# A change to a kernel

A Trainium2 kernel in raw Bass. Each change is traced through the code before it is run; then its result is given, and at the end why.

## The inputs

From the reference program:

~~~python
kernel_name = 'mk_macaron_d1_jaxref_r8_44c463'
~~~

The reference program's inputs, by name, type and shape:

~~~text
L0_attn_x: float32 [8, 256, 128]
L0_attn_w_qkv: float32 [3072, 128]
L0_attn_w_fproj: float32 [64, 32]
L0_attn_b_fproj: float32 [64]
L0_attn_w_out: float32 [128, 1024]
L0_attn_b_out: float32 [128]
L0_ffn_wg: float32 [64, 128]
L0_ffn_shared_w1: float32 [768, 128]
L0_ffn_shared_w2: float32 [128, 384]
L0_ffn_expert_w1: float32 [64, 768, 128]
L0_ffn_expert_w2: float32 [64, 128, 384]
~~~

## The kernel

This version passes the check below. Parts that the changes do not touch are left out, as marked.

~~~python
from contextlib import ExitStack
import numpy as np
import concourse.bass as bass
from concourse import mybir
F32 = mybir.dt.float32
BF16 = mybir.dt.bfloat16
I32 = mybir.dt.int32
U32 = mybir.dt.uint32
ALU = mybir.AluOpType
ACT = mybir.ActivationFunctionType
AX = mybir.AxisListType
P = 128
BATCH, SEQ, DIM = 8, 256, 128
TOKENS = BATCH * SEQ
TILES = TOKENS // P
TPB = SEQ // P
HEADS, DH, FREQS = 16, 64, 16
INNER = HEADS * DH
PAIRS = HEADS // 2
SCALE = DH ** -0.5
EXPERTS, TOPK, FFN, CAPACITY = 64, 8, 384, 160
# ... lines 22 to 25 left out
GE = 4
GT = GE * CAPACITY // P
GW = GE * CAPACITY
STEP_GROUPS = 2
STEP_EXPERTS = STEP_GROUPS * GE
STEPS = EXPERTS // STEP_EXPERTS
# ... lines 32 to 37 stand in the diff
EPS_F32 = float(np.finfo(np.float32).eps)
# ... lines 39 to 45 stand in the diff
        def sb(name, shape, dt=F32):
            return ctx.enter_context(nc.sbuf_tensor(f"{tag}_{name}", shape, dt))
        def sem(name):
            return ctx.enter_context(nc.semaphore(f"{tag}_{name}"))
# ... lines 50 to 56 stand in the diff
        xn_stored = sem("xn_stored")
        with ExitStack() as rctx:
            def rsb(name, shape, dt=F32):
                return rctx.enter_context(nc.sbuf_tensor(f"{tag}_{name}", shape, dt))
            def rsem(name):
                return rctx.enter_context(nc.semaphore(f"{tag}_{name}"))
            xn = rsb("xn", [P, TILES, DIM])
            xnT = rsb("xnT", [P, TOKENS])
            sq = half_shared
            st = rsb("st", [P, 4, TILES])
            pexp = rsb("pexp", [P, TILES])
# ... lines 68 to 95 left out
            dv = rsem("dv")
            sqd = rsem("sqd")
            rstd = rsem("rstd")
            exped = rsem("exped")
            tps = rsem("tps")
# ... lines 101 to 112 left out
            LOGB, RANKB, TRB, HB, OB, INVB = 0, 0, 2, 2, 6, 7
# ... lines 114 to 117 left out
            with nc.Block() as block:
                @block.sync
                def _(sp):
                    sp.dma_start(shsb[:, :], shw).then_inc(w_in, 16)
                    sp.dma_start(wgsb[:, :], wg).then_inc(w_in, 16)
                    for e in range(STEP_EXPERTS):
                        sp.dma_start(ring[:, e, :], wexp[e]).then_inc(w_landed[e], 16)
                    sp.wait_ge(dv, 6)
                    sp.dma_start(xn_dram.rearrange("(t p) d -> p t d", p=P), xn[:, :, :]).then_inc(xn_stored, 16)
                    y0 = ydram.rearrange("(c p r) d -> c p (r d)", p=P, r=TOPK)
                    for c in range(TILES):
                        sp.dma_start(y0[c], zeros[:, :]).then_inc(zeroed, 16)
                    sp.wait_ge(w_in, 32)
                @block.gpsimd
                def _(pool):
                    nc.gpsimd.memset(pexp[:, :], -0.5).then_inc(pconst, 1)
                    nc.gpsimd.memset(pre[:, :, 0:8, :], 0.0).then_inc(pconst, 1)
                    nc.gpsimd.iota(rowc[:, :, :].rearrange("p t k -> p (t k)"), [[1, TILES * TOPK]], base=0,
                                   channel_multiplier=0, allow_small_or_imprecise_dtypes=True).then_inc(pconst, 1)
                    pool.wait_ge(pconst, 1)
                    pool.wait_ge(dv, 5)
                    nc.gpsimd.tensor_tensor(st[:, 3, :], st[:, 2, :], pexp[:, :], ALU.pow).then_inc(rstd, 1)
                    for c in range(FC * BLOCKS):
                        b, f = c // FC, c % FC
                        pool.wait_ge(sh_c, c + 1)
                        nc.gpsimd.tensor_tensor(hid[:, b % 2, f, :], hid[:, b % 2, f, :], sil[:, c % 2, :],
                                                ALU.mult).then_inc(sh_a, 1)
                @block.vector
                def _(v):
                    n = [0]
                    def step(ins):
                        n[0] += 1
                        ins.then_inc(dv, 1)
                        v.wait_ge(dv, n[0])
                    def bc(ap, m):
                        return ap.unsqueeze(2).to_broadcast([P, TILES, m])
# ... lines 154 to 156 left out
                    v.wait_ge(sqd, 1)
                    step(nc.vector.tensor_reduce(st[:, 1, :], sq[:, :, :], AX.X, ALU.add))
                    step(nc.vector.tensor_scalar(st[:, 2, :], st[:, 1, :], 1.0 / DIM, EPS_LN, ALU.mult, ALU.add))
                    v.wait_ge(rstd, 1)
                    step(nc.vector.tensor_tensor(xn[:, :, :], xn[:, :, :], bc(st[:, 3, :], DIM), ALU.mult))
                    for c in range(BLOCKS):
                        v.wait_ge(tps, c + 1)
                        nc.vector.tensor_copy(xnT[:, c * BLK:(c + 1) * BLK], ps[:, TRB + c, :]).then_inc(tsb, 1)
# ... lines 165 to 172 left out
                    for t in range(TILES):
                        last = nc.vector.max(top[:, t, :], gate[:, t, :])
                    step(last)
                    for t in range(TILES):
                        last = nc.vector.max_index(topi[:, t, :], top[:, t, :], gate[:, t, :])
                    step(last)
                    step(nc.vector.tensor_copy(topf[:, :, :], topi[:, :, :]))
                    for t in range(TILES):
                        last = nc.vector.match_replace(work[:, t, :], top[:, t, :], gate[:, t, :], -1.0)
# ... lines 182 to 196 left out
                    for q in range(QUARTERS):
                        v.wait_ge(topr_in, q + 1)
                        last = nc.vector.tensor_tensor(
# ... lines 200 to 226 left out
                    with v.Fori(0, OT) as i:
                        for h in range(2):
# ... lines 229 to 235 left out
                            nc.vector.tensor_tensor(oh_m[:, h, :, :], iota_c[:, :, :], bk(lo_t[:, 1, :, :], COLS),
                                                    ALU.is_equal).then_inc(dv, 1)
                            v.wait_ge(dv, base + t + 1)
                            nc.vector.tensor_tensor(oh_c[:, h, 0:COLS, :], oh_m[:, h, :, :],
                                                    tokp1[:, :].unsqueeze(1).to_broadcast([P, COLS, TOPK]), ALU.mult)
                            nc.vector.tensor_tensor(oh_c[:, h, COLS:, :], oh_m[:, h, :, :],
                                                    bk(rowc[:, bass.ds(t, 1), :], COLS), ALU.mult).then_inc(oh, 1)
# ... lines 243 to 260 left out
                def _(pe):
                    nc.tensor.matmul(ps[:, INVB, 0:2 * COLS], zeros[:, 0:P // 2].bitcast(BF16),
                                     zeros[:, 0:COLS].bitcast(BF16), start=True, stop=True).then_inc(inv, 2)
                    pe.wait_ge(dv, 6)
                    for t in range(TILES):
                        mm = nc.tensor.transpose(ps[:, TRB + t // 4, (t % 4) * P:(t % 4 + 1) * P], xn[:, t, :],
                                                 ident[:, :])
                        if t % 4 == 3:
                            mm.then_inc(tps, 1)
# ... lines 270 to 276 left out
                    def up(c):
                        b, f, h = c // FC, c % FC, c % 2
                        if c == 0:
                            pe.wait_ge(tsb, BLOCKS)
# ... lines 281 to 322 left out
                def _(act):
                    act.wait_ge(dv, 3)
                    nc.scalar.activation(sq[:, :, :], xn[:, :, :], ACT.Square).then_inc(sqd, 1)
                    act.wait_ge(dv, 8)
                    nc.scalar.activation(gate[:, :, :], work[:, :, :], ACT.Exp).then_inc(exped, 1)
                    def repeat(q):
                        act.wait_ge(dv, 14)
                        nc.scalar.copy(
                            topr[:, :, :, :].rearrange("p t k e -> p (t k) e")[:, q * QC:(q + 1) * QC],
                            topf[:, :, :].rearrange("p t k -> p (t k)")[:, q * QC:(q + 1) * QC].unsqueeze(
                                2).to_broadcast([P, QC, EXPERTS])).then_inc(topr_in, 1)
# ... lines 334 to 337 left out
                    act.wait_ge(dv, 4)
                    for c in range(FC * BLOCKS):
# ... lines 340 to 346 left out
                        nc.scalar.copy(hid[:, b % 2, f, :], ps[:, HB + 2 * (c % 2), :]).then_inc(sh_c, 1)
# ... lines 348 to 352 left out
        with ExitStack() as ectx:
            def esb(name, shape, dt=F32):
                return ectx.enter_context(nc.sbuf_tensor(f"{tag}_{name}", shape, dt))
            def esem(name):
                return ectx.enter_context(nc.semaphore(f"{tag}_{name}"))
# ... lines 358 to 366 left out
            passed = esem("passed")
# ... lines 368 to 380 left out
            XB, HB, OB, GB = 0, 2, 6, 7
            with nc.Block() as block:
                @block.sync
                def _(sp):
                    with sp.Fori(1, STEPS) as i:
                        for e in range(STEP_EXPERTS):
                            sp.wait_ge(ob, STEP_EXPERTS * (i - 1) + e + 1)
                            sp.dma_start(ring[:, e, :], wexp[bass.ds(STEP_EXPERTS * i + e, 1), :, :].rearrange(
                                "e p c -> (e p) c")).then_inc(w_landed[e], 16)
                @block.gpsimd
                def _(pool):
                    def gather(i, g):
# ... lines 393 to 395 left out
                        nc.gpsimd.tensor_copy(tk[:, g, :], take[:, bass.ds(G * GT, GT)]).then_inc(tk_in, 1)
                        pool.wait_ge(tk_in, G + 1)
                        pool.sem_inc(passed, 1)
                        for s in range(GT):
                            nc.gpsimd.indirect_dma_start(
                                xg[:, g, s, :], None, xn_dram, bass.IndirectOffsetOnAxis(tk[:, g, s:s + 1], 0),
                                bounds_check=TOKENS - 1, oob_is_err=False).then_inc(got[g], 16)
                    def scatter(i, g):
# ... lines 404 to 406 left out
                        nc.gpsimd.tensor_copy(pt[:, g, :], put[:, bass.ds(G * GT, GT)]).then_inc(pt_in, 1)
                        pool.wait_ge(pt_in, G + 1)
                        pool.wait_ge(og_s, 2 * G + 2)
                        pool.sem_inc(passed, 1)
# ... lines 411 to 431 left out
                def _(pe):
# ... lines 433 to 472 left out
                    def step(i, first, last):
                        for e in range(STEP_EXPERTS):
                            g, r = e // GE, e % GE
                            if r == 2 and not (last and g == SG - 1):
                                turn_in(*((i, g + 1) if g < SG - 1 else (i + 1, 0)))
                            if e < STEP_EXPERTS - 1:
                                up(i, e + 1)
                            elif not last:
                                up(i + 1, 0)
                            down(i, e)
                            if r in (0, 1) and not (first and g == 0):
                                turn_out(*((i, g - 1) if g else (i - 1, SG - 1)), r)
# ... lines 485 to 494 left out
                def _(act):
# ... lines 496 to 515 left out
                    def step(i, first, last):
                        for e in range(STEP_EXPERTS):
                            g, r = e // GE, e % GE
                            if r == 2 and not (last and g == SG - 1):
                                group_in(*((i, g + 1) if g < SG - 1 else (i + 1, 0)))
                            if e < STEP_EXPERTS - 1:
                                silu(i, e + 1)
                            elif not last:
                                silu(i + 1, 0)
                            if r in (0, 1) and not (first and g == 0):
                                group_out(*((i, g - 1) if g else (i - 1, SG - 1)), r)
# ... lines 527 to 536 left out
                def _(v):
                    nc.vector.tensor_tensor(x[:, :, :], x[:, :, :], half_shared[:, :, :], ALU.add)
                    def product(i, e):
# ... lines 540 to 542 left out
                        nc.vector.tensor_tensor(hid[:, e % 2, :], sil[:, e % 2, :],
                                                ps[:, HB + 2 * (e % 2), 0:FC * CAPACITY], ALU.mult).then_inc(ac, 1)
# ... lines 545 to 551 left out
                    def step(i, first, last):
                        for e in range(STEP_EXPERTS):
                            if e < STEP_EXPERTS - 1:
                                product(i, e + 1)
                            elif not last:
                                product(i + 1, 0)
                            output(i, e)
                    product(0, 0)
                    step(0, True, False)
                    step(1, False, False)
# ... lines 562 to 606 stand in the diff
        def sb(name, shape, dt=F32):
            return ctx.enter_context(nc.sbuf_tensor(f"at_{name}", shape, dt))
        def sem(name):
            return ctx.enter_context(nc.semaphore(f"at_{name}"))
        QKW = 2 * P
        wq_sb = sb("wqkv", [P, PAIRS, 3 * P])
        wo_sb = sb("wout", [P, PAIRS, DIM])
        wf_sb = sb("wf", [2 * FREQS, QKW])
        four_sb = sb("four", [2 * FREQS, SEQ])
        bf_sb = sb("bf", [P, QKW])
        bo_sb = sb("bo", [P, DIM])
# ... lines 618 to 693 stand in the diff
        qT = sb("qT", [P, 2, SEQ])
        kT = sb("kT", [P, 2, 2, SEQ])
        nmax = sb("nmax", [P, 2, 2, TPB])
        rsum = sb("rsum", [P, 2, 2, TPB])
        rinv = sb("rinv", [P, 2, 2, TPB])
        prob = sb("prob", [P, 2, 2, TPB, SEQ])
# ... lines 700 to 705 stand in the diff
        vev, tq = sem("vev"), sem("tq")
        qkev = sem("qkev")
        sc, mx, ex = sem("sc"), sem("mx"), sem("ex")
        rc, pn = sem("rc"), sem("pn")
        pt, pte = sem("pt"), sem("pte")
        pv, oev = sem("pv"), sem("oev")
        op, res, z = sem("op"), sem("res"), sem("z")
        QB, VB, TB, SB, PB, OB = 0, 1, 2, 3, 5, 7
        AHEAD = 3
        def pair(b, p, ahead):
            return (b, p + ahead) if p + ahead < PAIRS else (b + 1, p + ahead - PAIRS)
        def earlier(b, p, back):
# ... lines 718 to 737 stand in the diff
                    pool.wait_ge(fadd, u + 1)
                    nc.gpsimd.tensor_tensor(m1[:, p % 2, :], m1[:, p % 2, :],
                                            fenc[:, :, :].rearrange("p t c -> p (t c)"), ALU.add).then_inc(msum, 1)
                def batch(b, last):
# ... lines 742 to 751 stand in the diff
                batch(0, False)
                with pool.Fori(1, BATCH - 1) as b:
                    batch(b, False)
# ... lines 755 to 761 stand in the diff
                        mm = nc.tensor.matmul(ps[:, QB, t * QKW:(t + 1) * QKW], xs[:, t * P:(t + 1) * P],
# ... lines 763 to 772 stand in the diff
                    after(pe, qkev, u)
                    for half in range(2):
                        for t in range(TPB):
                            mm = nc.tensor.transpose(ps[:, TB, half * SEQ + t * P:half * SEQ + (t + 1) * P],
                                                     m1[:, p % 2, t * QKW + half * P:t * QKW + (half + 1) * P],
                                                     ident[:, :])
# ... lines 779 to 797 left out
                def values(b, p):
                    u = PAIRS * b + p
                    pe.wait_ge(vev, u + 1)
# ... lines 801 to 816 left out
                def batch(b, first, last):
                    for p in range(PAIRS):
                        scores(b, p, 0)
                        scores(b, p, 1)
                        if there(b, p, -1, first, last):
                            turn(*pair(b, p, 1))
                        if there(b, p, 1, first, last):
                            turn_p(*earlier(b, p, 1), 0)
# ... lines 825 to 832 stand in the diff
                            qkv(b + 1, p + AHEAD - PAIRS, xnext)
                        if p == 1 and not first:
                            pe.wait_ge(res, b)
                        if there(b, p, 1, first, last):
# ... lines 837 to 845 stand in the diff
                    batch(b, False, False)
                batch(BATCH - 1, False, True)
                for h in range(2):
                    turn_p(BATCH - 1, PAIRS - 1, h)
                values(BATCH - 1, PAIRS - 1)
                project(BATCH - 1)
            @block.vector
            def _(v):
                def rotate(b, p):
# ... lines 855 to 860 left out
                    nc.vector.tensor_tensor(
                        m2[:, p % 2, :].rearrange("p (h s i) -> p h s i", h=4 * TPB, s=2), q[:, :, ::-1, :],
                        sin[:, :, :].rearrange("p t (h s i) -> p (t h) s i", h=4, s=2), ALU.mult).then_inc(rope, 1)
                def maximum(b, p, h):
                    u = PAIRS * b + p
                    v.wait_ge(sc, 2 * u + h + 1)
                    nc.vector.tensor_reduce(nmax[:, p % 2, h, :], ps[:, SB + h, :].rearrange("p (t k) -> p t k", t=TPB),
                                            AX.X, ALU.max, negate=True).then_inc(mx, 1)
                def normalise(b, p, h):
                    u = PAIRS * b + p
                    v.wait_ge(ex, 2 * u + h + 1)
                    nc.vector.reciprocal(rinv[:, p % 2, h, :], rsum[:, p % 2, h, :]).then_inc(rc, 1)
                    v.wait_ge(rc, 2 * u + h + 1)
                    for t in range(TPB):
# ... lines 875 to 886 stand in the diff
                        maximum(b, p, 0)
                        maximum(b, p, 1)
                        normalise(b, p, 0)
# ... lines 890 to 901 stand in the diff
                def take_v(b, p):
                    u = PAIRS * b + p
                    act.wait_ge(vp, u + 1)
# ... lines 905 to 910 stand in the diff
                    after(act, sc, 2 * (u - 1))
                    nc.scalar.copy(qT[:, p % 2, :], ps[:, TB, 0:SEQ])
                    for h in range(2):
                        r = slice(h * DH, (h + 1) * DH)
                        mm = nc.scalar.copy(kT[r, p % 2, h, :], ps[r, TB, SEQ:])
# ... lines 916 to 925 left out
                def take_p(b, p, h):
# ... lines 927 to 929 left out
                    nc.scalar.copy(pT[:, h, :, :].rearrange("p j q -> p (j q)"), ps[:, PB + h, :]).then_inc(pte, 1)
                def take_o(b, p):
# ... lines 932 to 935 left out
                    nc.scalar.copy(oT[:, p, :], ps[:, OB, 0:SEQ]).then_inc(oev, 1)
                def batch(b, first, last):
                    for p in range(PAIRS):
                        if there(b, p, 2, first, last):
                            take_o(*earlier(b, p, 2))
                        exps(b, p, 0)
                        if there(b, p, -1, first, last):
                            take_qk(*pair(b, p, 1))
# ... lines 944 to 952 stand in the diff
                take_qk(0, 0)
                batch(0, True, False)
                with act.Fori(1, BATCH - 1) as b:
                    batch(b, False, False)
                batch(BATCH - 1, False, True)
# ... lines 958 to 961 left out
def build(nc, t, out):
    with ExitStack() as ctx:
        def sb(name, shape, dt=F32):
            return ctx.enter_context(nc.sbuf_tensor(name, shape, dt))
        ps = ctx.enter_context(nc.psum_tensor("ps", [P, 8, BLK], F32))
        x = sb("x", [P, TILES, DIM])
        ident = sb("ident", [P, P])
# ... lines 969 to 971 left out
        before = sb("before", [P, P], BF16)
# ... lines 973 to 975 left out
        xn_dram = nc.dram_tensor("xn_rows", [TOKENS, DIM], F32, kind="Internal").ap()
        y_dram = [nc.dram_tensor(f"y_rows{i}", [YROWS, DIM], F32, kind="Internal").ap() for i in range(2)]
        x_in = ctx.enter_context(nc.semaphore("x_in"))
        c0 = ctx.enter_context(nc.semaphore("c0"))
        with nc.Block() as block:
            @block.sync
            def _(sp):
                sp.dma_start(x[:, :, :], t["x"].rearrange("(t p) d -> p t d", p=P)).then_inc(x_in, 16)
                sp.wait_ge(x_in, 16)
            @block.vector
            def _(v):
                nc.vector.memset(zeros[:, :], 0.0)
                nc.vector.memset(ones_bf[:, :], 1.0)
            @block.gpsimd
            def _(pool):
                nc.gpsimd.memset(ident[:, :], 1.0).then_inc(c0, 1)
                nc.gpsimd.memset(before[:, :], 1.0).then_inc(c0, 1)
                nc.gpsimd.iota(iota_e[:, :], [[1, EXPERTS]], base=0, channel_multiplier=0,
                               allow_small_or_imprecise_dtypes=True)
                nc.gpsimd.iota(iota_p[:, :, :], [[1, P], [0, TOPK]], base=0, channel_multiplier=0,
                               allow_small_or_imprecise_dtypes=True)
                nc.gpsimd.iota(iota_c[:, :, :], [[1, COLS], [0, TOPK]], base=0, channel_multiplier=0,
                               allow_small_or_imprecise_dtypes=True)
                nc.gpsimd.iota(tokp1[:, :], [[0, TOPK]], base=1, channel_multiplier=1,
                               allow_small_or_imprecise_dtypes=True)
                pool.wait_ge(c0, 2)
                nc.gpsimd.affine_select(out=ident[:, :], in_=ident[:, :], compare_op=ALU.is_equal, fill=0.0, base=0,
                                        pattern=[[-1, P]], channel_multiplier=1)
                nc.gpsimd.affine_select(out=before[:, :], in_=before[:, :], compare_op=ALU.is_gt, fill=0.0, base=0,
# ... lines 1005 to 1014 stand in the diff
    ang = np.repeat(pos * freqs.astype(np.float32), 2, axis=1)
    sin, cos = np.sin(ang), np.cos(ang)
    sign = np.where(np.arange(DH) < DH // 2, -1.0, 1.0).astype(np.float32)
    pf = pos * np.arange(1, FREQS + 1, dtype=np.float32)
    four = np.concatenate([np.sin(pf), np.cos(pf)], axis=1).T
    def tile(a):
        a = a.reshape(TPB, P, DH).transpose(1, 0, 2).astype(np.float32)
        return np.concatenate([np.float32(SCALE) * a] * 2 + [a] * 2, axis=2)
    return tile(cos), tile(sin * sign), np.ascontiguousarray(four).astype(np.float32)
def kernel(L0_attn_x, L0_attn_w_qkv, L0_attn_w_fproj, L0_attn_b_fproj, L0_attn_w_out, L0_attn_b_out, L0_ffn_wg,
# ... lines 1025 to 1031 stand in the diff
    wqkv = np.asarray(L0_attn_w_qkv).reshape(3, PAIRS, P, DIM).transpose(3, 1, 0, 2).reshape(DIM, PAIRS, 3 * P)
    wout = np.asarray(L0_attn_w_out).T.reshape(PAIRS, P, DIM).transpose(1, 0, 2)
    wf = np.asarray(L0_attn_w_fproj).T
    bf = np.asarray(L0_attn_b_fproj)
# ... lines 1036 to 1043 stand in the diff
        "bo": np.broadcast_to(np.asarray(L0_attn_b_out), (P, DIM)),
        "cos": cos, "sin": sin, "four": four,
    }
    arrays = {n: np.ascontiguousarray(a) for n, a in arrays.items()}
    nc = bacc.Bacc("TRN2", target_bir_lowering=False, num_devices=1)
    t = {n: nc.dram_tensor(f"in_{n}", a.shape, mybir.dt.from_np(a.dtype), kind="ExternalInput").ap()
# ... lines 1050 to 1054 left out
~~~

## The check

Each version is built for the chip and then run in the instruction-level simulator with its race detector on. The run must end, and the outputs must be finite and agree with the reference within bounds. A version can fail by a data race, a semaphore race, a deadlock, NaN or inf, wrong values, a read of memory that it has not written, or a refusal by the build. The simulator fills memory that was never written with NaN and refuses most reads of bytes that still belong to an earlier tile.

## Change 1, to the kernel above

~~~diff
--- before.py
+++ after.py
@@ -32,6 +32,7 @@
 BLK = 512
 BLOCKS = TOKENS // BLK
 YROWS = TOKENS * TOPK
+YB = 2
 RANK_CAP = 240.0
 FAR = 32768.0
 EPS_LN = 1e-5
@@ -39,7 +40,7 @@
 def after(eng, sem, count):
     if not isinstance(count, int) or count > 0:
         eng.wait_ge(sem, count)
-def ffn(nc, x, consts, w, ydram, xn_dram, ps, tag, out_dram=None):
+def experts(nc, x, wk, consts, w, ydram, xn_dram, ps, tag):
     wexp, shw, wg = w
     ident, iota_e, iota_p, iota_c, before, ones_bf, tokp1, zeros = consts
     with ExitStack() as ctx:
@@ -50,7 +51,6 @@
         ring = sb("ring", [P, STEP_EXPERTS, WCOLS])
         take = sb("take", [P, COLS], I32)
         put = sb("put", [P, COLS], I32)
-        wk = sb("wk", [P, TILES, TOPK])
         w_landed = [sem(f"w_landed{i}") for i in range(STEP_EXPERTS)]
         half_shared = sb("half_shared", [P, TILES, DIM])
         zeroed = sem("zeroed")
@@ -562,45 +562,38 @@
                     with v.Fori(2, STEPS - 1) as i:
                         step(i, False, False)
                     step(STEPS - 1, False, True)
-        with ExitStack() as cctx:
-            YB = 4
-            yt = cctx.enter_context(nc.sbuf_tensor(f"{tag}_yt", [P, 2, YB, TOPK * DIM], F32))
-            y_in = [cctx.enter_context(nc.semaphore(f"{tag}_y_in{q}")) for q in range(2)]
-            summed = cctx.enter_context(nc.semaphore(f"{tag}_summed"))
-            stored = cctx.enter_context(nc.semaphore(f"{tag}_stored"))
-            ysrc = ydram.rearrange("(c p r) d -> c p (r d)", p=P, r=TOPK)
-            QS = TILES // YB
-            with nc.Block() as block:
-                @block.sync
-                def _(sp):
-                    for q in range(QS):
-                        if q >= 2:
-                            sp.wait_ge(summed, TOPK * (q - 1))
-                        sp.dma_start(yt[:, q % 2, :, :], ysrc[q * YB:(q + 1) * YB].rearrange("c p w -> p c w")
-                                     ).then_inc(y_in[q % 2], 16)
-                    if out_dram is not None:
-                        dst = out_dram.rearrange("(t p) d -> p t d", p=P)
-                        for q in range(QS):
-                            sp.wait_ge(summed, TOPK * (q + 1))
-                            sp.dma_start(dst[:, q * YB:(q + 1) * YB, :], x[:, q * YB:(q + 1) * YB, :]
-                                         ).then_inc(stored, 16)
-                        sp.wait_ge(stored, 16 * QS)
-                @block.vector
-                def _(v):
-                    n = 0
-                    for q in range(QS):
-                        v.wait_ge(y_in[q % 2], 16 * (q // 2 + 1))
-                        for k in range(TOPK):
-                            if k:
-                                v.wait_ge(summed, n)
-                            for j in range(YB):
-                                t = q * YB + j
-                                last = nc.vector.scalar_tensor_tensor(
-                                    x[:, t, :], yt[:, q % 2, j, k * DIM:(k + 1) * DIM], wk[:, t, k:k + 1],
-                                    x[:, t, :], ALU.mult, ALU.add)
-                            n += 1
-                            last.then_inc(summed, 1)
-def attention(nc, x, attn_w, consts, ps):
+def weighted_sum(nc, x, wk, ydram, out_dram):
+    with ExitStack() as ctx:
+        yt = ctx.enter_context(nc.sbuf_tensor("ws_yt", [P, TILES, TOPK * DIM], F32))
+        y_in = [ctx.enter_context(nc.semaphore(f"ws_y_in{q}")) for q in range(TILES // YB)]
+        summed = ctx.enter_context(nc.semaphore("ws_summed"))
+        stored = ctx.enter_context(nc.semaphore("ws_stored"))
+        ysrc = ydram.rearrange("(c p r) d -> p c (r d)", p=P, r=TOPK)
+        dst = out_dram.rearrange("(t p) d -> p t d", p=P)
+        with nc.Block() as block:
+            @block.sync
+            def _(sp):
+                for q in range(TILES // YB):
+                    sp.dma_start(yt[:, q * YB:(q + 1) * YB, :], ysrc[:, q * YB:(q + 1) * YB, :]).then_inc(y_in[q], 16)
+                for q in range(TILES // YB):
+                    sp.wait_ge(summed, TOPK * (q + 1))
+                    sp.dma_start(dst[:, q * YB:(q + 1) * YB, :], x[:, q * YB:(q + 1) * YB, :]).then_inc(stored, 16)
+                sp.wait_ge(stored, 16 * (TILES // YB))
+            @block.vector
+            def _(v):
+                n = 0
+                for q in range(TILES // YB):
+                    v.wait_ge(y_in[q], 16)
+                    for k in range(TOPK):
+                        if k:
+                            v.wait_ge(summed, n)
+                        for t in range(q * YB, (q + 1) * YB):
+                            last = nc.vector.scalar_tensor_tensor(
+                                x[:, t, :], yt[:, t, k * DIM:(k + 1) * DIM], wk[:, t, k:k + 1], x[:, t, :],
+                                ALU.mult, ALU.add)
+                        n += 1
+                        last.then_inc(summed, 1)
+def attention(nc, x, wk, ydram, attn_w, consts, ps):
     wqkv, wout, wf, bf, bo, tabs, four = attn_w
     ident = consts[0]
     with ExitStack() as ctx:
@@ -618,76 +611,14 @@
         cos = sb("cos", [P, TPB, QKW])
         sin = sb("sin", [P, TPB, QKW])
         fenc = sb("fenc", [P, TPB, QKW])
-        xall = sb("xall", [P, TOKENS])
         xcur = sb("xcur", [P, SEQ])
         xnext = sb("xnext", [P, SEQ])
-        loaded = sem("loaded")
-        ready = sem("ready")
-        with ExitStack() as lctx:
-            xn = lctx.enter_context(nc.sbuf_tensor("at_xn", [P, TILES, DIM], F32))
-            sq = lctx.enter_context(nc.sbuf_tensor("at_sq", [P, TILES, DIM], F32))
-            st = lctx.enter_context(nc.sbuf_tensor("at_st", [P, 4, TILES], F32))
-            pexp = lctx.enter_context(nc.sbuf_tensor("at_pexp", [P, TILES], F32))
-            dv, sqd, rstd, tps, fe = (lctx.enter_context(nc.semaphore(f"at_{q}"))
-                                      for q in ("dv", "sqd", "rstd", "tps", "fe"))
-            with nc.Block() as block:
-                @block.sync
-                def _(sp):
-                    for dst, src in ((wq_sb[:, :, :], wqkv), (wo_sb[:, :, :], wout), (wf_sb[:, :], wf),
-                                     (four_sb[:, :], four), (bf_sb[:, :], bf), (bo_sb[:, :], bo),
-                                     (cos[:, :, :], tabs[0]), (sin[:, :, :], tabs[1])):
-                        sp.dma_start(dst, src).then_inc(loaded, 16)
-                    sp.wait_ge(loaded, 128)
-                @block.gpsimd
-                def _(pool):
-                    nc.gpsimd.memset(pexp[:, :], -0.5).then_inc(ready, 1)
-                    pool.wait_ge(ready, 1)
-                    pool.wait_ge(dv, 5)
-                    nc.gpsimd.tensor_tensor(st[:, 3, :], st[:, 2, :], pexp[:, :], ALU.pow).then_inc(rstd, 1)
-                @block.vector
-                def _(v):
-                    n = [0]
-                    def step(ins):
-                        n[0] += 1
-                        ins.then_inc(dv, 1)
-                        v.wait_ge(dv, n[0])
-                    def bc(ap):
-                        return ap.unsqueeze(2).to_broadcast([P, TILES, DIM])
-                    step(nc.vector.tensor_reduce(st[:, 0, :], x[:, :, :], AX.X, ALU.add))
-                    step(nc.vector.tensor_scalar(st[:, 0, :], st[:, 0, :], 1.0 / DIM, None, ALU.mult))
-                    step(nc.vector.tensor_tensor(xn[:, :, :], x[:, :, :], bc(st[:, 0, :]), ALU.subtract))
-                    v.wait_ge(sqd, 1)
-                    step(nc.vector.tensor_reduce(st[:, 1, :], sq[:, :, :], AX.X, ALU.add))
-                    step(nc.vector.tensor_scalar(st[:, 2, :], st[:, 1, :], 1.0 / DIM, EPS_LN, ALU.mult, ALU.add))
-                    v.wait_ge(rstd, 1)
-                    step(nc.vector.tensor_tensor(xn[:, :, :], xn[:, :, :], bc(st[:, 3, :]), ALU.mult))
-                    v.wait_ge(loaded, 128)
-                    nc.vector.tensor_tensor(x[:, :, :], x[:, :, :],
-                                            bo_sb[:, :].unsqueeze(1).to_broadcast([P, TILES, DIM]), ALU.add)
-                    v.wait_ge(fe, 1)
-                    step(nc.vector.tensor_tensor(fenc[:, :, :], ps[:, 0, :].rearrange("p (t c) -> p t c", t=TPB),
-                                                 bf_sb[:, :].unsqueeze(1).to_broadcast([P, TPB, QKW]), ALU.add))
-                    step(nc.vector.tensor_scalar(fenc[:, :, 0:P], fenc[:, :, 0:P], SCALE, None, ALU.mult))
-                    for c in range(BLOCKS):
-                        v.wait_ge(tps, c + 1)
-                        nc.vector.tensor_copy(xall[:, c * BLK:(c + 1) * BLK], ps[:, 2 + c, :])
-                @block.scalar
-                def _(act):
-                    act.wait_ge(dv, 3)
-                    nc.scalar.activation(sq[:, :, :], xn[:, :, :], ACT.Square).then_inc(sqd, 1)
-                @block.tensor
-                def _(pe):
-                    pe.wait_ge(loaded, 128)
-                    for t in range(TPB):
-                        mm = nc.tensor.matmul(ps[:, 0, t * QKW:(t + 1) * QKW], four_sb[:, t * P:(t + 1) * P],
-                                              wf_sb[:, :], start=True, stop=True)
-                    mm.then_inc(fe, 1)
-                    pe.wait_ge(dv, 6)
-                    for t in range(TILES):
-                        mm = nc.tensor.transpose(ps[:, 2 + t // 4, (t % 4) * P:(t % 4 + 1) * P], xn[:, t, :],
-                                                 ident[:, :])
-                        if t % 4 == 3:
-                            mm.then_inc(tps, 1)
+        xn = sb("xn", [P, TPB, DIM])
+        yt = sb("yt", [P, TILES, TOPK * DIM])
+        bst = sb("bst", [P, TPB, 6])
+        mv = sb("mv", [P, TPB, 2])
+        st = sb("st", [P, 2, TPB])
+        pexp = sb("pexp", [P, TPB])
         m1 = sb("m1", [P, 2, TPB * QKW])
         m2 = sb("m2", [P, 2, TPB * QKW])
         vsb = sb("v", [P, PAIRS, TPB, P])
@@ -700,6 +631,10 @@
         pT = sb("pT", [P, 2, TPB, SEQ])
         oT = sb("oTh", [P, PAIRS, SEQ])
         passed = sem("passed")
+        loaded, fe, fs, const = sem("loaded"), sem("fe"), sem("fs"), sem("const")
+        y_in, summed = sem("y_in"), sem("summed")
+        bn, agg, var, rstd = sem("bn"), sem("agg"), sem("var"), sem("rstd")
+        xnd, biased, xt = sem("xnd"), sem("biased"), sem("xt")
         xc, xx = sem("xc"), sem("xx")
         qk, vp = sem("qk"), sem("vp")
         rope, fadd, msum = sem("rope"), sem("fadd"), sem("msum")
@@ -718,20 +653,34 @@
             return (b, p - back) if p >= back else (b - 1, p - back + PAIRS)
         def there(b, p, back, first, last):
             return not (first and p - back < 0) and not (last and p - back >= PAIRS)
+        LN_STATS, LN_MEAN, LN_APPLY, LN_BIAS = 0, 1, 2, 3
+        LN_TURN = 3
+        LOADS = 8
         with nc.Block() as block:
+            @block.sync
+            def _(sp):
+                ysrc = ydram.rearrange("(c p r) d -> p c (r d)", p=P, r=TOPK)
+                for b in range(BATCH):
+                    ts = slice(TPB * b, TPB * (b + 1))
+                    sp.dma_start(yt[:, ts, :], ysrc[:, ts, :]).then_inc(y_in, 16)
+                    sp.wait_ge(y_in, 16 * (b + 1))
             @block.gpsimd
             def _(pool):
+                nc.gpsimd.memset(pexp[:, :], -0.5).then_inc(const, 1)
+                pool.wait_ge(const, 1)
                 nc.gpsimd.memset(kT[:, :, :, :], 0.0).then_inc(z, 1)
                 def load_cur(b):
                     after(pool, vp, PAIRS * b)
+                    pool.wait_ge(xx, b + 1)
                     pool.sem_inc(passed, 1)
-                    nc.gpsimd.tensor_copy(xcur[:, :], xall[:, bass.ds(b * SEQ, SEQ)]).then_inc(xc, 1)
-                def load_next(b):
-                    after(pool, vp, PAIRS * (b - 1) + AHEAD)
-                    pool.sem_inc(passed, 1)
-                    nc.gpsimd.tensor_copy(xnext[:, :], xall[:, bass.ds(b * SEQ, SEQ)]).then_inc(xx, 1)
+                    nc.gpsimd.tensor_copy(xcur[:, :], xnext[:, :]).then_inc(xc, 1)
+                def root(b):
+                    pool.wait_ge(var, b + 1)
+                    nc.gpsimd.tensor_tensor(st[:, 1, :], st[:, 0, :], pexp[:, :], ALU.pow).then_inc(rstd, 1)
                 def add(b, p):
                     u = PAIRS * b + p
+                    if isinstance(u, int) and u == 0:
+                        pool.wait_ge(fs, 2)
                     pool.wait_ge(rope, u + 1)
                     nc.gpsimd.tensor_tensor(m1[:, p % 2, :], m1[:, p % 2, :], m2[:, p % 2, :],
                                             ALU.add).then_inc(fadd, 1)
@@ -742,10 +691,11 @@
                     for p in range(PAIRS):
                         if there(b, p, -2, False, last):
                             add(*pair(b, p, 2))
-                        if p == 0 and not last:
-                            load_next(b + 1)
+                        if p == LN_MEAN and not last:
+                            root(b + 1)
                         if p == PAIRS - AHEAD and not last:
                             load_cur(b + 1)
+                root(0)
                 load_cur(0)
                 add(0, 0)
                 add(0, 1)
@@ -755,7 +705,7 @@
                 batch(BATCH - 1, True)
             @block.tensor
             def _(pe):
-                def qkv(b, p, xs):
+                def qkv(b, p, xs, turned=None):
                     u = PAIRS * b + p
                     after(pe, rope, u)
                     for t in range(TPB):
@@ -763,10 +713,18 @@
                                               wq_sb[:, p, 0:QKW], start=True, stop=True)
                     mm.then_inc(qk, 1)
                     after(pe, vev, u)
+                    if p == (AHEAD + LN_TURN) % PAIRS and turned is not None:
+                        pe.wait_ge(xx, turned)
                     for t in range(TPB):
                         mm = nc.tensor.matmul(ps[:, VB, t * P:(t + 1) * P], xs[:, t * P:(t + 1) * P],
                                               wq_sb[:, p, QKW:], start=True, stop=True)
                     mm.then_inc(vp, 1)
+                def turn_x(b, v_taken):
+                    pe.wait_ge(xnd, b + 1)
+                    after(pe, vev, v_taken)
+                    for t in range(TPB):
+                        mm = nc.tensor.transpose(ps[:, VB, SEQ + t * P:SEQ + (t + 1) * P], xn[:, t, :], ident[:, :])
+                    mm.then_inc(xt, 1)
                 def turn(b, p):
                     u = PAIRS * b + p
                     pe.wait_ge(msum, u + 1)
@@ -825,8 +783,10 @@
                             turn_p(*earlier(b, p, 1), 1)
                         if p == 1 and not first:
                             project(b - 1)
+                        if p == LN_TURN and not last:
+                            turn_x(b + 1, PAIRS * b + p + AHEAD)
                         if p + AHEAD < PAIRS:
-                            qkv(b, p + AHEAD, xcur)
+                            qkv(b, p + AHEAD, xcur, None if last else b + 2)
                         elif not last:
                             if p + AHEAD == PAIRS:
                                 pe.wait_ge(xx, b + 1)
@@ -837,9 +797,17 @@
                             values(*earlier(b, p, 1))
                         if p == PAIRS - 1 and not last:
                             pe.wait_ge(xc, b + 2)
+                pe.wait_ge(loaded, 16 * LOADS)
+                for t in range(TPB):
+                    mm = nc.tensor.matmul(ps[:, QB, t * QKW:(t + 1) * QKW], four_sb[:, t * P:(t + 1) * P],
+                                          wf_sb[:, :], start=True, stop=True)
+                mm.then_inc(fe, 1)
+                turn_x(0, 0)
+                pe.wait_ge(fs, 1)
+                pe.wait_ge(xx, 1)
+                for p in range(AHEAD):
+                    qkv(0, p, xnext)
                 pe.wait_ge(xc, 1)
-                for p in range(AHEAD):
-                    qkv(0, p, xcur)
                 turn(0, 0)
                 batch(0, True, False)
                 with pe.Fori(1, BATCH - 1) as b:
@@ -875,12 +843,49 @@
                         mm = nc.vector.tensor_scalar(prob[:, p % 2, h, t, :], prob[:, p % 2, h, t, :],
                                                      rinv[:, p % 2, h, t:t + 1], None, ALU.mult)
                     mm.then_inc(pn, 1)
+                def choice(b, k):
+                    if k == 0:
+                        v.wait_ge(y_in, 16 * (b + 1))
+                    after(v, summed, TOPK * b + k)
+                    for j in range(TPB):
+                        t = bass.ds(TPB * b + j, 1)
+                        mm = nc.vector.scalar_tensor_tensor(
+                            x[:, t, :], yt[:, t, k * DIM:(k + 1) * DIM],
+                            wk[:, t, k:k + 1].rearrange("p a b -> p (a b)"), x[:, t, :], ALU.mult, ALU.add)
+                    mm.then_inc(summed, 1)
+                def stats(b):
+                    v.wait_ge(summed, TOPK * (b + 1))
+                    for j in range(TPB):
+                        mm = nc.vector.bn_stats(bst[:, j, :], x[:, bass.ds(TPB * b + j, 1), :].rearrange(
+                            "p a d -> p (a d)"))
+                    mm.then_inc(bn, 1)
+                def mean(b):
+                    v.wait_ge(bn, b + 1)
+                    for j in range(TPB):
+                        mm = nc.vector.bn_aggr(mv[:, j, :], bst[:, j, :])
+                    mm.then_inc(agg, 1)
+                    v.wait_ge(agg, b + 1)
+                    nc.vector.tensor_scalar(st[:, 0, :], mv[:, :, 1], EPS_LN, None, ALU.add).then_inc(var, 1)
+                def apply(b):
+                    v.wait_ge(rstd, b + 1)
+                    after(v, xt, b)
+                    for j in range(TPB):
+                        mm = nc.vector.tensor_scalar(
+                            xn[:, j, :], x[:, bass.ds(TPB * b + j, 1), :].rearrange("p a d -> p (a d)"),
+                            mv[:, j, 0:1], st[:, 1, j:j + 1], ALU.subtract, ALU.mult)
+                    mm.then_inc(xnd, 1)
+                def bias(b):
+                    v.wait_ge(xnd, b + 1)
+                    xs = x[:, bass.ds(TPB * b, TPB), :]
+                    nc.vector.tensor_tensor(xs, xs, bo_sb[:, :].unsqueeze(1).to_broadcast([P, TPB, DIM]),
+                                            ALU.add).then_inc(biased, 1)
                 def residual(b):
+                    v.wait_ge(biased, b + 1)
                     v.wait_ge(op, b + 1)
                     xs = x[:, bass.ds(TPB * b, TPB), :]
                     nc.vector.tensor_tensor(xs, ps[:, OB, 0:SEQ].rearrange("p (t d) -> p t d", t=TPB), xs,
                                             ALU.add).then_inc(res, 1)
-                def batch(b, first, last):
+                def batch(b, first, last, more):
                     for p in range(PAIRS):
                         if there(b, p, -2, first, last):
                             rotate(*pair(b, p, 2))
@@ -890,12 +895,41 @@
                         normalise(b, p, 1)
                         if p == 1 and not first:
                             residual(b - 1)
+                        if more:
+                            choice(b + 2, p)
+                        if not last:
+                            if p == LN_STATS:
+                                stats(b + 1)
+                            if p == LN_MEAN:
+                                mean(b + 1)
+                            if p == LN_APPLY:
+                                apply(b + 1)
+                            if p == LN_BIAS:
+                                bias(b + 1)
+                for k in range(TOPK):
+                    choice(0, k)
+                stats(0)
+                mean(0)
+                for k in range(TOPK // 2):
+                    choice(1, k)
+                apply(0)
+                bias(0)
+                v.wait_ge(fe, 1)
+                v.wait_ge(loaded, 16 * LOADS)
+                nc.vector.tensor_tensor(fenc[:, :, :], ps[:, QB, :].rearrange("p (t c) -> p t c", t=TPB),
+                                        bf_sb[:, :].unsqueeze(1).to_broadcast([P, TPB, QKW]), ALU.add
+                                        ).then_inc(fs, 1)
+                v.wait_ge(fs, 1)
+                nc.vector.tensor_scalar(fenc[:, :, 0:P], fenc[:, :, 0:P], SCALE, None, ALU.mult).then_inc(fs, 1)
+                for k in range(TOPK // 2, TOPK):
+                    choice(1, k)
                 rotate(0, 0)
                 rotate(0, 1)
-                batch(0, True, False)
-                with v.Fori(1, BATCH - 1) as b:
-                    batch(b, False, False)
-                batch(BATCH - 1, False, True)
+                batch(0, True, False, True)
+                with v.Fori(1, BATCH - 2) as b:
+                    batch(b, False, False, True)
+                batch(BATCH - 2, False, False, False)
+                batch(BATCH - 1, False, True, False)
                 residual(BATCH - 1)
             @block.scalar
             def _(act):
@@ -905,6 +939,11 @@
                     after(act, pv, 2 * (u - PAIRS + 1))
                     nc.scalar.copy(vsb[:, p, :, :].rearrange("p t d -> p (t d)"), ps[:, VB, 0:TPB * P]
                                    ).then_inc(vev, 1)
+                def take_x(b):
+                    act.wait_ge(xt, b + 1)
+                    after(act, vp, PAIRS * (b - 1) + AHEAD)
+                    after(act, xc, b)
+                    nc.scalar.copy(xnext[:, :], ps[:, VB, SEQ:]).then_inc(xx, 1)
                 def take_qk(b, p):
                     u = PAIRS * b + p
                     act.wait_ge(tq, u + 1)
@@ -944,9 +983,16 @@
                         if there(b, p, 1, first, last):
                             take_p(*earlier(b, p, 1), 0)
                             take_p(*earlier(b, p, 1), 1)
+                        if p == LN_TURN and not last:
+                            take_x(b + 1)
                         exps(b, p, 1)
                         if there(b, p, -AHEAD, first, last):
                             take_v(*pair(b, p, AHEAD))
+                for dst, src in ((wq_sb[:, :, :], wqkv), (wo_sb[:, :, :], wout), (wf_sb[:, :], wf),
+                                 (four_sb[:, :], four), (bf_sb[:, :], bf), (bo_sb[:, :], bo),
+                                 (cos[:, :, :], tabs[0]), (sin[:, :, :], tabs[1])):
+                    act.dma_start(dst, src).then_inc(loaded, 16)
+                take_x(0)
                 act.wait_ge(z, 1)
                 for p in range(AHEAD):
                     take_v(0, p)
@@ -1005,10 +1051,12 @@
                                         pattern=[[1, P]], channel_multiplier=-1)
         consts = (ident, iota_e, iota_p, iota_c, before, ones_bf, tokp1, zeros)
         fw = (t["wexp"], t["shw"], t["wg"])
-        ffn(nc, x, consts, fw, y_dram[0], xn_dram, ps, "f1")
-        attention(nc, x, (t["wqkv"], t["wout"], t["wf"], t["bf"], t["bo"], (t["cos"], t["sin"]), t["four"]),
-                  consts, ps)
-        ffn(nc, x, consts, fw, y_dram[1], xn_dram, ps, "f2", out_dram=out)
+        wk = sb("wk", [P, TILES, TOPK])
+        experts(nc, x, wk, consts, fw, y_dram[0], xn_dram, ps, "f1")
+        attention(nc, x, wk, y_dram[0],
+                  (t["wqkv"], t["wout"], t["wf"], t["bf"], t["bo"], (t["cos"], t["sin"]), t["four"]), consts, ps)
+        experts(nc, x, wk, consts, fw, y_dram[1], xn_dram, ps, "f2")
+        weighted_sum(nc, x, wk, y_dram[1], out)
 def tables():
     pos = np.arange(SEQ, dtype=np.float32)[:, None]
     freqs = np.float32(10000.0) ** (-np.arange(0, DH, 2, dtype=np.float32) / np.float32(DH))
@@ -1025,7 +1073,7 @@
            L0_ffn_shared_w1, L0_ffn_shared_w2, L0_ffn_expert_w1, L0_ffn_expert_w2):
     import concourse.bacc as bacc
     from concourse.bass_utils import run_bass_kernel_spmd
-    def experts(w1, w2):
+    def joined(w1, w2):
         a = np.asarray(w1).transpose(0, 2, 1)
         b = np.asarray(w2).transpose(0, 2, 1).reshape(-1, FC, P, DIM).transpose(0, 2, 1, 3).reshape(-1, P, FC * DIM)
         return np.ascontiguousarray(np.concatenate([a, b], axis=2))
@@ -1036,8 +1084,8 @@
     cos, sin, four = tables()
     arrays = {
         "x": np.asarray(L0_attn_x).reshape(TOKENS, DIM),
-        "wexp": experts(L0_ffn_expert_w1, L0_ffn_expert_w2),
-        "shw": experts(np.asarray(L0_ffn_shared_w1)[None], np.asarray(L0_ffn_shared_w2)[None])[0],
+        "wexp": joined(L0_ffn_expert_w1, L0_ffn_expert_w2),
+        "shw": joined(np.asarray(L0_ffn_shared_w1)[None], np.asarray(L0_ffn_shared_w2)[None])[0],
         "wg": np.asarray(L0_ffn_wg).T,
         "wqkv": wqkv, "wout": wout,
         "wf": np.concatenate([wf] * 4, axis=1), "bf": np.broadcast_to(np.concatenate([bf] * 4), (P, 4 * DH)),
~~~

### Trace

1. The hunks in order.
- Constants: `YB = 2`.
- `ffn` becomes `experts`, and `wk` is now passed in instead of being allocated there.
- The combine block leaves `ffn`. `weighted_sum` has `yt` [P,16,1024], `y_in[0..7]`, `summed`, `stored`.
- `attention` takes `wk` and `ydram`. `xall` and the whole setup block go away. New: `xn`, `yt`, `bst`, `mv`, `st`, `pexp` and about a dozen semaphores.
- SP: eight `yt` loads.
- Pool: `pexp` memset, `root`, `load_cur` now copies `xnext`, `fs` wait in `add`.
- PE: `qkv` with `turned`, `turn_x` into the upper half of bank VB=1, and a prologue using QB=0.
- DVE: `choice`, `stats`, `mean`, `apply`, `bias`, a `biased` wait in `residual`, a prologue, and batches split 0 / 1..5 / 6 / 7.
- ACT: `take_x`, and the eight parameter DMAs on `loaded`.
- `build`: `wk` made globally. `joined` is a rename.

2. Space. `yt` is 16*1024*4 = 64 KiB per partition, while `xall` (8 KiB) and the setup tiles leave. The printed attention tiles are roughly 12+4+1+1+1+0.5+6+2+1+64+8+8+2+4+8+4+8, about 135 KiB. With `x` and the constants, about 155 KiB, against the 208 KiB or so that the Trainium skill's SBUF page gives as usable. There is room.

3. Names across phases. `wk` is written in the first `experts`, read in attention and rewritten in the second `experts`; Block ends separate these. `y_dram[0]` is scattered before attention's Block and read inside it. `x` lacks the weighted sum when attention starts, and `choice` adds it. This holds.

4. `y_in`. SP issues the load for b and waits for 16*(b+1) before the next, so one DMA at a time is counted. `choice(0,0)` waits 16, `choice(1,0)` waits 32, `choice(2,0)` in batch 0 waits 48. No two in-flight transfers can share a count.

5. `summed`. Each `choice` adds 1. After the prologue the count is 16; `choice(2,0)` waits 8*2+0=16, and `choice(7,7)`, in batch 5, waits 63. `stats(1)` in batch 0 waits 16, which is met. In batch 0 at p=0, `choice(2,0)` comes before `stats(1)`; they touch different tiles of `x`. `batch(BATCH - 2, False, False, False)` stops `choice(8,·)`. Counts agree.

6. Layer norm chain. `stats(b)` gives `bn` b+1, `mean` waits it, `agg` b+1, then `var` b+1. Pool `root(b)` waits `var` and gives `rstd` b+1, for which `apply(b)` waits. Could `mean(b+1)` overwrite `st[:,0]` while Pool reads it? `apply(b)` waited for `rstd` b+1 before that, so no. `xn` is rewritten by `apply(b)` after `xt >= b`, meaning `turn_x(b-1)` is complete.

7. Bank VB. In batch b at p=3, `turn_x(b + 1, PAIRS * b + p + AHEAD)` waits `vev >= 8b+6`, so `take_v(b,5)` has finished reading; the latest V matmul is (b,5). Then `qkv(b,6)` with `turned = b+2`: (3+3)%8 = 6, so it waits `xx >= b+2` before its V matmul, after ACT's `take_x(b+1)` has read the bank. For b=7 `turned` is None and no `turn_x` exists. No collision.

8. `xnext`. `take_x(b+1)` waits `vp >= 8b+3` (the three `xnext` readers) and `xc >= b+1` (Pool's copy). `xcur` is rewritten by `load_cur(b+1)` after `vp >= 8b+8` and `xx >= b+2`. Both are covered.

9. Cycle search in the steady batch. PE `turn_x` at p=3 needs `xnd` b+2, from DVE at p=2, which needs `rstd` from Pool at p=1, which needs `var` from DVE at p=1. ACT reaches `take_x` after `take_p(b,2)`, whose transposes PE issued before `turn_x`. All waits point backwards.

10. Prologue order. ACT issues DMAs, then `take_x(0)` waits `xt` 1. PE waits `loaded` 128, does the QB matmuls, `fe`, then `turn_x(0,0)` waits `xnd` 1. DVE does `choice(0,0..7)`, `stats(0)`, `mean(0)`, `choice(1,0..3)`, `apply(0)`. Pool's `root(0)` precedes `load_cur(0)`, so `rstd` 1 arrives. No deadlock. QB: PE's `pe.wait_ge(fs, 1)` keeps `qkv(0,0)` behind DVE's read. `fenc` reaches Pool through `fs` 2 in `add(0,0)`.

11. The removed block also carried `v.wait_ge(loaded, 128)` immediately before DVE added `bo_sb` to `x`. Where is it now? The DVE prologue reads:
`apply(0)` / `bias(0)` / `v.wait_ge(fe, 1)` / `v.wait_ge(loaded, 16 * LOADS)`.
`bias(0)` reads `bo_sb[:, :].unsqueeze(1).to_broadcast(...)` and waits only `xnd >= 1`, which DVE itself raises. The wait on `loaded` stands after it.

12. Does an indirect chain order the `bo_sb` DMA before `bias(0)`? DVE's earlier waits are `y_in` 16 and 32 (SP's DMAs of `yt`), `summed`, `bn`, `agg`, `rstd`. `rstd` comes from Pool, which waited `const` and `var` only. ACT issues `(bo_sb[:, :], bo)` sixth and raises only `loaded`. Before `bias(0)` none of SP, Pool or DVE waits for `loaded`, `fe`, `xt` or `xx`. The Trainium skill's DMA page says data has landed only once the full semaphore increment has arrived, and that nothing orders DMAs across the engines, so the later-issued or other-queue `y_in` proves nothing. The DMA write of `bo_sb` and the DVE read are unordered. The prologue's long `choice` work may make the bytes present in time, but it makes no order.

13. Remaining operands. `cos`, `sin` and `bf_sb` are read by DVE after the `loaded` wait; `wf_sb`, `four_sb` and `wq_sb` by PE after its own. Later `bias(b+1)` calls follow that DVE wait. `bn_stats` writes 6 values and `bn_aggr` 2, from 128-wide rows. `wk[:, t, k:k+1]` as a scalar with a loop-held offset is a [P,1] operand; the Trainium skill does not say whether a register offset is refused there, a small residual risk of a build refusal.

14. Weighing. The one fault found is `bias(0)` reading `bo_sb` without any path from `loaded`. It exists on every schedule as an unordered pair, so the race detector should report it. An unwritten read would need the small transfer to be late past two `yt` loads and more than twenty DVE instructions, which is less likely. The expected first failure is a data race on `bo_sb`.

Verdict before the run: it fails with a data race (chance of passing: 5 in 100).

### Result

The version failed with a data race.

~~~text
RaceCondition: Single-core race (core 0)
READ(at_bo) without proper synchronization with prior op WRITE(at_bo) that updates at_loaded to 96, but this READ only waited on at_loaded >= 0. The prior op is SDMA packets on HWDGE queue of Activation (qActDynamicHW) engines 0,1,2,3,4,5,6,7,8,9,10,11,12,13,14,15 (#5 on engine 0).
Prior Instruction I-4590 : ACT DMACopy out=[dt.float32@at_bo_set:[[128, 128], [1, 128]]] in=[dt.float32@in_bo_set:[[128, 128], [1, 128]]] queue=qActDynamicHW mode=Copy oob_is_err=True cce_op=AluOpType.bypass single_packet=False ant_dge_precooked=True  update:S[at_loaded]+=16
Current Instruction I-3548 : DVE TensorTensor wait:S[at_xnd]>=1 out=[dt.float32@x_set:[[2048, 128], [1, 256]]] in=[dt.float32@x_set:[[2048, 128], [1, 256]], dt.float32@at_bo_set:[[128, 128], [0, 2], [1, 128]]] op=AluOpType.add  update:S[at_biased]++1
~~~

## Trying a fix

Steps 11 and 12 found this fault. `at_loaded` 96 is the sixth parameter DMA's update; its READ partner, DVE's TensorTensor waiting `at_xnd` 1, is `bias(0)`. The load of `bo_sb` must be complete before it, so the existing `loaded` wait belongs above that call.

~~~diff
--- before.py
+++ after.py
@@ -914,7 +914,7 @@
                     choice(1, k)
                 apply(0)
+                v.wait_ge(loaded, 16 * LOADS)
                 bias(0)
                 v.wait_ge(fe, 1)
-                v.wait_ge(loaded, 16 * LOADS)
                 nc.vector.tensor_tensor(fenc[:, :, :], ps[:, QB, :].rearrange("p (t c) -> p t c", t=TPB),
                                         bf_sb[:, :].unsqueeze(1).to_broadcast([P, TPB, QKW]), ALU.add
~~~

The count 128 is the total of the eight DMAs, so `bo_sb` has landed before `bias(0)`, and later DVE reads of `bf_sb`, `cos` and `sin` stay covered. ACT issues all eight before its first wait, so the earlier wait closes no cycle; `apply(0)` has already let PE reach `turn_x(0, 0)`. No space or count changes. The remaining risk is a second fault in the steady batches or left-out lines that the stopped run never reached. Chance of passing: 88 in 100.

The patched version passed the check.

The run confirms that moving the wait cures the fault and that no other hid behind it in build or simulator; the patched version was not run on a chip. It gives up only the overlap of `bias(0)` with loads still in flight. The forecast's "let PE reach `turn_x(0, 0)`" is off: PE reaches it after its own `loaded` wait and the QB matmuls, and `apply(0)` lets it pass.

## Why change 1 failed

In the kernel before change 1, `v.wait_ge(loaded, 128)` stood directly before the add of `bo_sb`. In change 1 the first such add on DVE, `bias(0)`, stands before that wait, and no other semaphore orders the load ahead of it. The deciding rule is in the Trainium skill's DMA page: data has landed only when the full increment has arrived, and nothing orders DMAs across the 16 engines. A chip is exposed too: if the load were late, stale bytes would enter `x`. The long `choice` work probably hides this (not run).

The trace in hindsight. Steps 11 and 12 decided it, the first by the position of the wait, the second by following every earlier DVE wait. The patched version settles, for build and simulator, the doubt in step 13 about the loop-held `wk` scalar, which it keeps. It also bears out that the tiles fit, as step 2 concluded (its printed attention tiles recount to about 134.7 KiB, the small statistics tiles included), and the absence of a deadlock argued in steps 9 and 10. Step 2 estimated the constants without all their lines.

To carry over. When a setup block is dissolved into a pipeline, find for every operand its loads fill the first reader on each engine, and check that a wait on the full load count is ordered before that reader, either on the reader's own engine or through a semaphore that another engine raises after such a wait.
